# A change to a kernel

A Trainium2 kernel in raw Bass. Each change is traced through the code before it is run; then its result is given, and at the end why.

## The inputs

From the reference program:

~~~python
kernel_name = 'mk_conv_preact_d4_conv_nhwc1024_f3d105'
~~~

The reference program's inputs, by name, type and shape:

~~~text
x: float32 [4, 16, 16, 1024]
L0_conv_Wq: float32 [1024, 1024]
L0_conv_Wk: float32 [1024, 256]
L0_conv_Wv: float32 [1024, 256]
L0_conv_q_gamma: float32 [1024]
L0_conv_q_beta: float32 [1024]
L0_conv_q_mean: float32 [1024]
L0_conv_q_var: float32 [1024]
L0_conv_v_gamma: float32 [256]
L0_conv_v_beta: float32 [256]
L0_conv_v_mean: float32 [256]
L0_conv_v_var: float32 [256]
L0_conv_rel_pos_emb: float32 [31, 31, 256, 1]
L1_conv_Wq_lb: float32 [8, 64, 1024]
L1_conv_Wk_lb: float32 [8, 64, 1024]
L1_conv_Wv_lb: float32 [8, 64, 1024]
L1_conv_Wq_la: float32 [8, 64, 1024]
L1_conv_Wk_la: float32 [8, 64, 1024]
L1_conv_Wv_la: float32 [8, 64, 1024]
L1_conv_Wo: float32 [1024, 1024]
L2_conv_qkv_w: float32 [1024, 3072]
L2_conv_qkv_b: float32 [3072]
L2_conv_proj_w: float32 [1024, 1024]
L2_conv_proj_b: float32 [1024]
L2_conv_rel_pos_h: float32 [111, 64]
L2_conv_rel_pos_w: float32 [55, 64]
L3_conv_filters: float32 [3, 3, 1, 1]
L3_conv_core0: float32 [32, 4]
L3_conv_core1: float32 [64, 64]
L3_conv_core2: float32 [64, 64]
L3_conv_core3: float32 [4, 32]
L3_conv_bias: float32 [1024]
~~~

## The kernel

This version passes the check below. Parts that the changes do not touch are left out, as marked.

~~~python
from contextlib import ExitStack
import numpy as np
import concourse.bass as bass
from concourse import mybir
F32 = mybir.dt.float32
F32R = mybir.dt.float32r
BF16 = mybir.dt.bfloat16
ALU = mybir.AluOpType
ACT = mybir.ActivationFunctionType
AX = mybir.AxisListType.X
P = 128
B = 4
SIDE = 16
N = SIDE * SIDE
T = B * N
C = 1024
CK = C // P
HALF = 512
PAIRS = 8
# ... lines 20 to 29 left out
STAGES = ((1, 0), (1, 1), (2, 0), (2, 1))
ITEMS = len(STAGES) * PAIRS
SLOTS0 = 24
Q_BLOCKS = (0, 2, 4, 6, 1, 3, 5, 7)
# ... lines 34 to 44 left out
def build(nc, A, out):
    outer = ExitStack()
    with outer:
# ... lines 48 to 54 left out
        PS = outer.enter_context(nc.psum_tensor("PS", [P, 8, HALF], F32))
# ... lines 56 to 82 left out
        def carve(at, shape, dt=F32, base=arena_at):
            names[0] += 1
            t = nc.alloc_sbuf_tensor_at(f"part_{names[0]}", shape, dt, offset=base + 4 * at)
            return t[tuple(slice(None) for _ in shape)]
# ... lines 87 to 100 left out
        def half_blocks():
            at, n = {}, HB0
            def put(*keys):
                nonlocal n
                for key in keys:
                    at[key] = n
                    n += 1
            for layer in (1, 2):
                put(*((layer, kind, 0, half) for half in range(2) for kind in "VQ"))
                for j in range(PAIRS):
                    if j not in (0, PAIRS // 2):
                        put(*((layer, "Q", j, half) for half in range(2)))
                    put(*((layer, "K", j, half) for half in range(2)))
                    if j + 1 < PAIRS:
                        put(*((layer, "V", j + 1, half) for half in range(2)))
                    if j == PAIRS // 2 - 1:
                        put(*((layer, "Q", j + 1, half) for half in range(2)))
                    if j in (PAIRS // 2 - 1, PAIRS - 1):
                        second = j // (PAIRS // 2)
                        for o in range(CK):
                            halves = ((0, 1) if not second else ("again0", "again1")) if layer == 1 else (second,)
                            put(*((layer, "O", o, half) for half in halves))
            assert n == HB_TOTAL
            return at
        block_at = half_blocks()
        sources = [None] * CK + [CK + 2 * n + half for n in Q_BLOCKS for half in range(2)]
        slots = {}
        def take(key, layer, kind, number, halves=range(2)):
            for half in halves:
                slots[key, half] = len(sources)
                sources.append(block_at[layer, kind, number, half])
        def take_block(i, kind, halves=range(2)):
            take((i, kind), STAGES[i // PAIRS][0], kind, i % PAIRS, halves)
        for half, first in ((0, ((0, "Q"), (0, "K"), (1, "Q"))), (1, ((0, "Q"), (1, "Q"), (0, "K")))):
            for i, kind in first:
                take_block(i, kind, (half,))
        take_block(0, "V", (0,))
        for i in range(ITEMS):
            s, j = i // PAIRS, i % PAIRS
# ... lines 140 to 150 stand in the diff
            take((3, "O", o), 2, "O", o, (1,) if o < 6 else range(2))
        slot_of, turn_of, landed_at, before_it = [], [], [], []
        for n in range(len(sources)):
            slot = n % 2 if n < SLOTS0 else (n - SLOTS0) % 3
            earlier = [k for k in range(n) if slot_of[k] == slot]
            slot_of.append(slot)
# ... lines 157 to 162 left out
        def w_load(sp, n):
            if before_it[n] is not None:
# ... lines 165 to 172 left out
            for i, src in enumerate((of_v, of_k)):
                dst = raw[:, 2 * P * i:2 * P * i + 2 * P].rearrange("p (b n) -> p b n", b=2)
                sp.dma_start(dst, src).then_inc(w_landed[s], 16)
        def w_split(pool, n):
            raw, hi, lo = w_slot(n)
            pool.wait_ge(w_landed[slot_of[n]], landed_at[n])
            if before_it[n] is not None:
# ... lines 180 to 187 left out
        class Norm:
# ... lines 189 to 233 left out
            def y(self, eng, c, ytmp):
                i, h = self.batch(c), int(eng is nc.scalar)
# ... lines 236 to 238 left out
                for b in (2 * h, 2 * h + 1):
                    k = c * B + b
                    dst, src = ytmp[:, c % 2, b * N:(b + 1) * N], xT[:, c, b * N:(b + 1) * N]
                    scale, shift = coef[:, i, 0, k:k + 1], coef[:, i, 1, k:k + 1]
                    if h:
                        last = nc.scalar.activation(dst, src, ACT.Identity, bias=shift, scale=scale)
                    else:
                        last = nc.vector.tensor_scalar(dst, src, scale, shift, ALU.mult, ALU.add)
                last.then_inc(self.y_act if h else self.y_dve, 1)
            def rest(self, eng, c, ytmp):
                h = int(eng is nc.gpsimd)
# ... lines 250 to 276 left out
        class HalfNorm:
# ... lines 278 to 293 left out
            def image(self, t, c, b):
                at = (2 * (t % 2) + b) * N
# ... lines 296 to 316 left out
            def y(self, eng, t, c):
                b, g, done = (0, CK * t + c, self.y_act) if eng is nc.scalar else (1, CK * t + c, self.y_dve)
# ... lines 319 to 322 left out
                dst, k = self.ytmp[:, c % 2, b * N:(b + 1) * N], 2 * c + b
# ... lines 324 to 328 left out
                ins.then_inc(done, 1)
# ... lines 330 to 345 left out
def layer0(nc, A, outer, g):
    PS, xT, ident, identb, maskb, mv = (g[x] for x in ("PS", "xT", "ident", "identb", "maskb", "mv"))
    bn, bias, neghalf = (g[x] for x in ("bn", "bias", "neghalf"))
    sem, sb, carve, consts_in, x_in = (g[x] for x in ("sem", "sb", "carve", "consts_in", "x_in"))
# ... lines 350 to 418 left out
    def project_dve(dve):
# ... lines 420 to 487 left out
        def place_q(turn):
            for n in range(4 * turn, 4 * turn + 4):
                jp, j2, ph = Q_BLOCKS[n] // 4, Q_BLOCKS[n] // 2 % 2, Q_BLOCKS[n] % 2
                dve.wait_ge(q_tr, n + 1)
                for bank in range(2):
                    for h2 in range(2):
                        src = PS[64 * h2:64 * h2 + 64, 4 + bank, :].rearrange("p (c y x) -> p c y x", c=4, x=SIDE)
                        dst = Qs[64 * j2:64 * j2 + 64, jp:jp + 1, :]\
                            .rearrange("p a (x y g h) -> p (a g) y x h", x=SIDE, y=SIDE, h=2)[
                                :, 4 * bank:4 * bank + 4, 8 * ph:8 * ph + 8, :, h2]
                        last = nc.vector.tensor_copy(dst, src)
# ... lines 499 to 503 left out
    def project_act(act, in_between):
# ... lines 505 to 510 left out
        for i, (dst, at) in enumerate(((VT[:, 0, :], 0), (VT[:, 1, :], 2), (KT[:, 0, :], 4), (KT[:, 1, :], 6))):
# ... lines 512 to 515 left out
            src = PS[:, at:at + 2, :].rearrange("p a n -> p (a n)")
            if i < 2:
                ins = nc.scalar.activation(dst, src, ACT.Identity, bias=bns[:, 3, 8 + i:9 + i],
                                           scale=bns[:, 2, 8 + i:9 + i])
            else:
                dst = dst.rearrange("p (b j t) -> p b t j", b=B, j=4)
                src = src.rearrange("p (b t j) -> p b t j", b=B, j=4)
                ins = nc.scalar.activation(dst, src, ACT.Copy)
# ... lines 524 to 530 left out
        def evac_q(jp, some):
            for k in some:
                n = 4 * jp + k
                q, at = Q_BLOCKS[n], 2 * (k % 2)
                w_wait_used(act, 2 * n + 9)
                nc.scalar.activation(qT[:, k % 2, :], PS[:, at:at + 2, :].rearrange("p a n -> p (a n)"),
                                     ACT.Identity, bias=bns[:, 3, q:q + 1],
                                     scale=bns[:, 2, q:q + 1]).then_inc(q_evac, 1)
        for jp in range(2):
            for b in (2 * jp, 2 * jp + 1):
                exp_k(b)
            evac_q(jp, range(2))
            if jp:
                in_between()
            evac_q(jp, range(2, 4))
    def project_pe(pe, in_between):
# ... lines 547 to 581 left out
        def transpose_q(n, k):
            pe.wait_ge(q_evac, n + 1)
            pe.wait_ge(q_placed, n + 1)
            for tt in range(8):
                m = nc.tensor.transpose(PS[:, 4 + tt // 4, (tt % 4) * P:(tt % 4) * P + P],
                                        qT[:, k % 2, tt * P:tt * P + P], ident[:, :])
# ... lines 588 to 608 left out
def later_layers(nc, A, out, outer, g):
    PS, xT, XB, ident, identb, maskb, bias = (g[x] for x in ("PS", "xT", "XB", "ident", "identb", "maskb", "bias"))
    ttA, ttB, r2c, neghalf = (g[x] for x in ("ttA", "ttB", "r2c", "neghalf"))
    sem, sb, carve, norm, x_part = (g[x] for x in ("sem", "sb", "carve", "norm", "x_part"))
    w_load, w_split, w_slot, w_wait_used = (g[x] for x in ("w_load", "w_split", "w_slot", "w_wait_used"))
    w_used, w_ready, slot_of, slots = (g[x] for x in ("w_used", "w_ready", "slot_of", "slots"))
# ... lines 615 to 621 left out
    AT = carve(8192, [P, 2, B * HEADS0 * N])
    A2 = carve(0, [P, 2, SIDE, SIDE, SIDE], base=first_half)
    rows_of = {3: (0, SIDE // 2 - 1), 1: (0, SIDE), 2: (0, SIDE - 1), 0: (SIDE // 2, SIDE)}
    G = {1: carve(8192, [P, 16, N]), 0: carve(14336, [P, 8, N]),
         2: carve(0, [P, 15, N], base=second_half), 3: carve(3840, [P, 7, N], base=second_half)}
    windows = carve(12288, [P, 2, 4, 2, 8, SIDE])
    c0 = carve(5888, [TT, 8, 4, 4], base=second_half)
    c1 = carve(6016, [TT, 8, 2, 8], base=second_half)
    c2 = carve(6144, [TT, 8, 8, 8], base=second_half)
    c3 = carve(6656, [TT, 8, 4, 4], base=second_half)
    term = carve(6784, [TT, HALF], base=second_half)
    total = carve(7296, [TT, HALF], base=second_half)
    oh = carve(0, [P, CK, HALF], F32R)
# ... lines 635 to 645 stand in the diff
    own_rel = carve(22016, [P, 2, 4, 48])
# ... lines 647 to 653 stand in the diff
    Mh = carve(0, [P, CK, C], F32R, base=second_half)
    Ml = carve(10240, [P, CK, C], F32R)
    BD = [carve(at, [TT, 8, P], F32R) for at in (18432, 8192)]
    K = w_raw[:, 0, :].rearrange("p (a n) -> p a n", a=2)
    kt = w_raw[:, 1, :].rearrange("p (a n) -> p a n", a=2)
    Kh = w_hi[:, 0, :].rearrange("p (a n) -> p a n", a=2)
    Kl = w_hi[:, 1, :].rearrange("p (a n) -> p a n", a=2)
    taps = carve(0, [P, 9], base=g["apart_at"])
    near_x = carve(16, [P, 3, SIDE], base=g["apart_at"])
    near_y = carve(64, [P, 3, 2, SIDE], base=g["apart_at"])
    kx = carve(160, [P, 3, SIDE], base=g["apart_at"])
    kxt = carve(208, [P, 3, SIDE], base=g["apart_at"])
# ... lines 666 to 688 left out
    t_done = sem("t_done")
    p_out = [sem(f"p_out{a}") for a in range(2)]
    p_in = [sem(f"p_in{a}") for a in range(2)]
# ... lines 692 to 699 left out
    rel_sum = sem("rel_sum")
# ... lines 701 to 719 left out
    for t in rows_of:
        y0, y1 = rows_of[t]
        wide = HALF // (SIDE * (y1 - y0))
        for x in range(0, SIDE, wide):
            groups.append(("G", (t, x, wide)))
    def add_keys_groups(b, mc):
        groups.extend(("K", (b, mc, nh)) for nh in range(2))
# ... lines 727 to 738 left out
    quads = [(t, x0) for t in rows_of for x0 in range(0, SIDE, 4)]
# ... lines 740 to 743 left out
    def shifts(t):
        r = []
        for y in range(*rows_of[t]):
            for mc in range(2):
                first, last = max(8 * mc, y + 8 * t - 15), min(8 * mc + 7, y + 8 * t - 8, 15)
                if first <= last:
                    n, src, dst = SIDE * (last - first + 1), SIDE * (first - y + 15 - 8 * t), SIDE * (first - 8 * mc)
                    r.append((slice(src, src + n), y, slice(dst, dst + n), mc))
        return r
    SHIFTED = {t: 16 * len(shifts(t)) for t in rows_of}
    def shift(eng, t):
        evacuated(eng, max(i for i, (kind, d) in enumerate(groups) if kind == "G" and d[0] == t))
        for src, y, dst, mc in shifts(t):
            eng.dma_start(A2[dst, mc, y, :, :].rearrange("p x g -> p (x g)"), G[t][src, y - rows_of[t][0], :])\
                .then_inc(shifted[t], 16)
    def read_g():
        for i, (kind, d) in enumerate(groups):
            if kind == "G":
                t, x, wide = d
                y0, y1 = rows_of[t]
                rows = P if t < 3 else 7 * SIDE
                nc.vector.wait_ge(pe_group, i + 1)
                src = PS[0:rows, i % 8, 0:SIDE * wide * (y1 - y0)].rearrange("p (x y g) -> p y x g", x=wide, g=SIDE)
                dst = G[t][0:rows, :, :].rearrange("p y (x g) -> p y x g", g=SIDE)[:, :, x:x + wide, :]
                nc.vector.tensor_copy(dst, src).then_inc(dve_evac, 1)
# ... lines 769 to 782 left out
    def add_shifted(b, mc, nh):
        i = at_group["K", (b, mc, nh)]
# ... lines 785 to 788 left out
        dst = AT[:, mc, b * C:b * C + C].rearrange("p (h y x) -> p x y h", y=SIDE, x=SIDE)[:, 8 * nh:8 * nh + 8, :, :]
        src = PS[:, i % 8, :].rearrange("p (x y h) -> p x y h", x=8, y=SIDE)
        more = A2[:, mc, :, :, :].rearrange("p y x g -> p x y g")[:, 8 * nh:8 * nh + 8, :, HEADS0 * b:HEADS0 * b + HEADS0]
        nc.vector.tensor_tensor(dst, src, more, ALU.add).then_inc(dve_evac, 1)
    def lambda_pe(pe, some):
        for i in some:
# ... lines 795 to 798 left out
            if kind == "G":
# ... lines 800 to 805 left out
                rows, w = 8 if t < 3 else 7, SIDE * (y1 - y0)
                for x in range(x0, x0 + wide):
                    k = quads.index((t, x // 4 * 4))
                    pe.wait_ge(window_ready, k + 1)
                    for jp in range(2):
                        table = windows[:, k % 2, x % 4, jp, 0:rows, :].rearrange("p a b -> p (a b)")
                        m = nc.tensor.matmul(bank[0:rows * SIDE, (x - x0) * w:(x - x0) * w + w], table,
                                             Qs[:, jp, x * N + SIDE * y0:x * N + SIDE * y1], start=jp == 0, stop=jp == 1)
            elif kind == "K":
# ... lines 815 to 817 left out
                for jp in range(2):
                    rhs = Qs[:, jp, :].rearrange("p (x y g) -> p x y g", x=SIDE, y=SIDE)[
                        :, 8 * nh:8 * nh + 8, :, HEADS0 * b:HEADS0 * b + HEADS0]
                    m = nc.tensor.matmul(bank, ks[:, b, jp, mc * P:mc * P + P], rhs, start=jp == 0, stop=jp == 1)
            else:
                b, nh, vt = d
                if nh == vt == 0:
                    evacuated(pe, at_group["K", (b, 0, 1)])
# ... lines 826 to 877 left out
    def lambda_sp(sp):
        w_wait_used(sp, SLOTS0 - 1)
        for to, name in ((c0, "c0"), (c3, "c3")):
            sp.dma_start(to.rearrange("p a b c -> p (a b c)"), A[name].partition_broadcast(TT)).then_inc(cores_in, 16)
        for to, name in ((c1, "c1"), (c2, "c2")):
            sp.dma_start(to.rearrange("p a b c -> p (a b c)"), A[name]).then_inc(cores_in, 16)
# ... lines 884 to 886 left out
    def lambda_pool(pool):
# ... lines 888 to 891 left out
        def term_of_a(r, to):
            for a in range(4):
                o = to[:, 64 * a:64 * a + 64].rearrange("p (h o q) -> p h o q", h=2, o=4)
                i0 = c0[:, r, a, :].rearrange("p (h o q) -> p h o q", h=1, q=1).broadcast_to([TT, 2, 4, 8])
                i1 = c1[:, r, :, :].rearrange("p h (o q) -> p h o q", o=1).broadcast_to([TT, 2, 4, 8])
                last = nc.gpsimd.tensor_tensor(o, i0, i1, ALU.mult)
            return last
        def term_of_b(half):
            def term_of(r, to):
                for o2 in range(4):
                    o = to[:, 128 * o2:128 * o2 + 128].rearrange("p (o c q) -> p o c q", o=4, c=8)
                    i0 = c2[:, r, 4 * half + o2, :].rearrange("p (o c q) -> p o c q", o=1, q=1).broadcast_to([TT, 4, 8, 4])
                    i1 = c3[:, r, :, :].rearrange("p o (c q) -> p o c q", c=1).broadcast_to([TT, 4, 8, 4])
                    last = nc.gpsimd.tensor_tensor(o, i0, i1, ALU.mult)
# ... lines 906 to 930 left out
    def squares(i):
        return 4 if layer_of(i) == 2 else 3
    def prob_at(i, qt):
        return sum(hi - lo for lo, hi in spans(i)[:qt])
    S, PT, O, X = 2, 4, 6, 7
    REL = (X, 0)
    LO_KEYS = 2 * PAIRS
    LAST = ITEMS - 1
    def bank_of(i, kind):
        return {(0, "Q"): 0, (1, "Q"): 2, (0, "V"): O}.get((i, kind), {"Q": X, "K": 1, "V": 0}[kind])
# ... lines 941 to 948 stand in the diff
    def attention_pe(pe):
        def chunk_of(key, c, rhs, bank):
            n = slots[key, c // 4]
            _, hi, lo = w_slot(n)
            if c % 4 == 0:
# ... lines 954 to 959 left out
        def project(i, kind, chunks):
            if i == ITEMS:
                return
            s, h = i // PAIRS, STAGES[i // PAIRS][1]
            for c in chunks:
                if c == 0 and kind == "K" and i:
                    pe.wait_ge(k_hi, i)
                    pe.wait_ge(k_lo, i)
                if c == 0 and kind == "Q" and i > 1:
                    pe.wait_ge(q_hi, i)
                    pe.wait_ge(q_lo, i)
                    if i - 1 >= LO_KEYS:
                        pe.wait_ge(rel_evac, 2 * (i - 1 - LO_KEYS) + 2)
                if c == 0 and kind == "V" and i:
                    pe.wait_ge(v_turned, i)
                    if LO_KEYS <= i + 1 < ITEMS:
                        pe.wait_ge(rel_evac, 2 * (i + 1 - LO_KEYS) + 2)
                    if s and i % PAIRS == 1:
                        pe.wait_ge(sum_done, CK * s)
                if c == 0 and (i, kind) in ((0, "Q"), (0, "K"), (1, "Q"), (0, "V")):
                    evacuated(pe, len(groups) - 8 + bank_of(i, kind))
                if i % PAIRS == 0 and kind == "Q" or (i, kind) == (1, "Q"):
                    norm.ready(s, c)
                chunk_of((i, kind), c, lambda hl, c: x_part(hl, h, c), bank_of(i, kind))
        def scores(i, a):
# ... lines 985 to 991 left out
            for qt, (lo, hi) in enumerate(spans(i)):
                at = qt * N
                qs, cols = slice(a * N + qt * P, a * N + qt * P + P), slice(a * N + lo, a * N + hi)
                for k, (x, y) in enumerate(((qh[i % 2], kh), (qh[i % 2], kl), (ql[i % 2], kh))):
                    for hh in range(2):
                        rows = slice(64 * hh, 64 * hh + 64)
                        m = nc.tensor.matmul(PS[:, S + 2 * a + hh, at + lo:at + hi], x[rows, qs], y[rows, cols],
# ... lines 999 to 1001 left out
        def attend(i, a):
            pe.wait_ge(p_in[a], 16 * (i + 1))
# ... lines 1004 to 1010 left out
            n = squares(i)
            turned_p = probT[:, a, 0:8 * P * n // 4].rearrange("p (q h s j) -> p q h s j", q=4, h=2, s=n)
            if layer_of(i) == 2:
                for kt_ in range(2):
                    for hh in range(2):
                        rhs = turned_p[:, :, hh, kt_::2, :].rearrange("p q s j -> p s q j")
                        m = nc.tensor.matmul(PS[64 * hh:64 * hh + 64, O, a * N:a * N + N],
                                             v[:, 2 * a + kt_, 64 * hh:64 * hh + 64], rhs, start=kt_ == 0, stop=kt_ == 1)
            else:
# ... lines 1020 to 1022 left out
                for hh in range(2):
                    col = a * N + hh * P
                    for kt_, sq, width, to in ((whole, w_sq, N, col), (part, p_sq, P, col + p_col)):
                        for r in range(2):
                            rhs = turned_p[:, :, hh, sq, r::2].rearrange("p q s j -> p s q j")
                            m = nc.tensor.matmul(PS[64 * r:64 * r + 64, O, to:to + width // 2],
                                                 v[:, 2 * a + kt_, 64 * hh:64 * hh + 64], rhs,
                                                 start=kt_ == whole, stop=kt_ == part)
            m.then_inc(o_done, 1)
        def relative(i):
            if i == ITEMS or layer_of(i) == 1:
# ... lines 1034 to 1040 left out
            for tt in range(4):
                for k, (x, y) in enumerate(((qh[i % 2], rel_hi), (qh[i % 2], rel_lo), (ql[i % 2], rel_hi))):
                    for hh in range(2):
                        rows = slice(64 * hh, 64 * hh + 64)
                        to = PS[:, REL[hh], 64 * tt:64 * tt + 64].rearrange("p (t n) -> p t n", t=2)
                        m = nc.tensor.matmul(to, x[rows, tt * P:tt * P + P], y[rows, :, 32 * hh:32 * hh + 32],
                                             start=k == 0, stop=k == 2)
                        if (tt, k) == (3, 2):
                            m.then_inc(rel_done, 1)
        def out_block(s, o, chunks):
            for c in chunks:
                beside = 6 if s == 3 else 2
                if c == 0 and o >= beside:
                    pe.wait_ge(sum_done, CK * s + o - beside + 1)
                if c == 0 and s < 3 and o == 0:
                    pe.wait_ge(o_hi, PAIRS * (s + 1))
                    pe.wait_ge(o_lo, PAIRS * (s + 1))
                if c == 0 and s < 3 and o == 1:
                    pe.wait_ge(v_turned, PAIRS * (s + 1) + 1)
                if s == 3 and o == 0:
                    pe.wait_ge(o_hi, PAIRS * s + c + 1)
                    pe.wait_ge(o_lo, PAIRS * s + c + 1)
                if s == 3 and c == 0 and o == 0:
                    pe.wait_ge(k_hi, ITEMS)
                    pe.wait_ge(k_lo, ITEMS)
                if s == 3 and c == 0 and o == 1:
                    pe.wait_ge(rel_evac, 2 * (ITEMS - LO_KEYS))
                if s == 3 and c == 0 and 2 <= o < 5:
                    pe.wait_ge(p_exp, 4 * LAST + o - 1)
                if s == 3 and c == 0 and o == 5:
                    pe.wait_ge(v_turned, ITEMS)
                chunk_of((s, "O", o), c, lambda hl, c: (oh, ol)[hl][:, c, :], out_bank(s, o))
        def build_m(i):
            if i % 4 == 0:
                pe.wait_ge(bd_ready, i // 4 + 1)
            if i == 1:
                pe.wait_ge(o_hi, ITEMS)
                pe.wait_ge(o_lo, ITEMS)
            if i >= 2:
                pe.wait_ge(m_lo, i - 1)
            for s in range(2):
                m = nc.tensor.matmul(PS[:, M_BANKS[i % 2], s * 256:s * 256 + 256], BD[(i // 4) % 2][:, (2 * i + s) % 8, :],
                                     ttA[:, :], start=True, stop=True)
            m.then_inc(m_done, 1)
# ... lines 1085 to 1088 left out
        for c in range(4):
            project(0, "Q", range(c, c + 1))
            project(0, "K", range(c, c + 1))
            project(1, "Q", range(c, c + 1))
        project(0, "Q", range(4, CK))
        project(1, "Q", range(4, CK))
        project(0, "K", range(4, CK))
        project(0, "V", range(0, 4))
        score_block(0)
        project(1, "K", range(CK))
        project(0, "V", range(4, CK))
        project(2, "Q", range(CK))
# ... lines 1101 to 1133 stand in the diff
                build_m(k)
        for o in range(6, CK):
            for half in range(2):
                out_block(3, o, range(4 * half, 4 * half + 4))
                for k in M_AFTER[o, half]:
                    build_m(k)
    def attention_act(act):
        def take_v(i):
            act.wait_ge(v_in, 16 * (i + 1))
            if i:
                act.wait_ge(o_done, 2 * i)
            dst = v.rearrange("p t (b c) -> p t b c", b=4)
            nc.scalar.activation(dst, vB.rearrange("p (b t c) -> p t b c", b=4, t=4), ACT.Copy).then_inc(v_ready, 1)
        def exps(i, k):
            n = 4 * i + k
            act.wait_ge(p_max, n + 1)
            if n >= 2:
                act.wait_ge(t_done, n - 1)
            for qt, (lo, hi) in enumerate(spans(i)):
                at = prob_at(i, qt)
                last = nc.scalar.activation(prob[:, n % 2, at:at + hi - lo], PS[:, S + k, qt * N + lo:qt * N + hi],
                                            ACT.Exp, bias=nmax[:, k, qt:qt + 1], accum_out=psum_[:, k, qt:qt + 1])
            last.then_inc(p_exp, 1)
        def normalize(i, k):
            n = 4 * i + k
            act.wait_ge(p_exp, n + 1)
            act.wait_ge(p_rec, n + 1)
            for qt, (lo, hi) in enumerate(spans(i)):
                p = prob[:, n % 2, prob_at(i, qt):prob_at(i, qt) + hi - lo]
                last = nc.scalar.activation(p, p, ACT.Copy, scale=prec[:, k, qt:qt + 1])
            last.then_inc(p_norm, 1)
        def evac_q(i):
            if i == ITEMS:
                return
            product_done(act, (i, "Q"))
            if i >= 2:
                act.wait_ge(s_done, 4 * i - 4)
            if layer_of(i) == 1:
                nc.scalar.activation(qh[i % 2], PS[:, bank_of(i, "Q"), :], ACT.Copy).then_inc(q_hi, 1)
            else:
                if i > LO_KEYS:
                    act.wait_ge(rel_done, 2 * (i - LO_KEYS) - 2)
                nc.scalar.activation(qh[i % 2], PS[:, bank_of(i, "Q"), :], ACT.Identity,
                                     bias=bias[:, i % PAIRS:i % PAIRS + 1]).then_inc(q_hi, 1)
        def evac_relative(i):
            if i == ITEMS or layer_of(i) == 1:
                return
            if i > LO_KEYS:
                act.wait_ge(strips_out, 16 * (i - LO_KEYS))
            for hh in range(2):
                act.wait_ge(rel_done, 2 * (i - LO_KEYS) + hh + 1)
                nc.scalar.activation(all_rel[:, :, :, hh, :],
                                     PS[:, REL[hh], 0:4 * 64].rearrange("p (t a n) -> p t a n", t=4, a=2), ACT.Copy).then_inc(rel_evac, 1)
            strips_to_dram(act, i)
        def evac_k(i):
            if i == ITEMS:
                return
            product_done(act, (i, "K"))
            if layer_of(i) == 1:
                ins = nc.scalar.activation(kh, PS[:, bank_of(i, "K"), :], ACT.Copy, scale=SCALE)
            else:
                ins = nc.scalar.activation(kh, PS[:, bank_of(i, "K"), :], ACT.Identity, bias=bias[:, 8 + i % PAIRS:9 + i % PAIRS])
            ins.then_inc(k_hi, 1)
        def evac_o(i):
            s, j = i // PAIRS, i % PAIRS
            act.wait_ge(o_done, 2 * i + 2)
            if s and j == 0:
                product_done(act, (s - 1, "O", CK - 1))
            hi, src = o_parts(i)[0], o_source(i)
            if layer_of(i) == 1:
                ins = nc.scalar.activation(hi, src, ACT.Copy)
            else:
                ins = nc.scalar.activation(hi, src, ACT.Identity, bias=bias[:, 16 + j:17 + j])
            ins.then_inc(o_hi, 1)
        evac_q(0)
        evac_q(1)
# ... lines 1210 to 1240 stand in the diff
        src = PS[:, O, :]
        return src.rearrange("p (b r c) -> p b r c", b=2, c=CK) if layer_of(i) == 1 else src
    def o_parts(i):
        j = i % PAIRS
        if layer_of(i) == 1:
            return tuple(t.rearrange("p c (b j r) -> p b j r c", b=2, j=PAIRS)[:, :, j, :, :] for t in (oh, ol))
        return tuple(t[:, j, :] for t in (oh, ol))
    def attention_dve(dve):
        def maxima(i, k):
# ... lines 1250 to 1259 left out
            else:
                dve.wait_ge(rel_sum, n - 4 * LO_KEYS + 1)
                nc.vector.scalar_tensor_tensor(scores, scores, SCALE, both_rel[:, n % 2, :, :, :].rearrange("p a h w -> p (a h w)"),
                                               ALU.mult, ALU.add).then_inc(rel_added, 1)
                dve.wait_ge(rel_added, n - 4 * LO_KEYS + 1)
# ... lines 1265 to 1276 stand in the diff
            nc.vector.reciprocal(prec[:, k, :], psum_[:, k, :]).then_inc(p_rec, 1)
        def turn_values(i):
            product_done(dve, (i, "V"))
            if i:
                dve.wait_ge(v_ready, i)
            src = PS[:, bank_of(i, "V"), :].rearrange("p (t q c) -> p t q c", t=4, q=4)
            dst = vB.rearrange("p (q t c) -> p t q c", q=4, t=4)
            nc.vector.transpose(dst, src).then_inc(v_turned, 1)
        def rest_of_q(i):
            if i == ITEMS:
                return
            dve.wait_ge(q_hi, i + 1)
            if layer_of(i) == 1:
                ins = nc.vector.tensor_tensor(ql[i % 2], PS[:, bank_of(i, "Q"), :], qh[i % 2].bitcast(F32), ALU.subtract)
            else:
                ins = nc.vector.scalar_tensor_tensor(ql[i % 2], PS[:, bank_of(i, "Q"), :], bias[:, i % PAIRS:i % PAIRS + 1],
                                                     qh[i % 2].bitcast(F32), ALU.add, ALU.subtract)
            ins.then_inc(q_lo, 1)
        def rest_of_k(i):
            dve.wait_ge(k_hi, i + 1)
            if layer_of(i) == 1:
                ins = nc.vector.scalar_tensor_tensor(kl, PS[:, bank_of(i, "K"), :], SCALE, kh.bitcast(F32), ALU.mult, ALU.subtract)
            else:
                ins = nc.vector.scalar_tensor_tensor(kl, PS[:, bank_of(i, "K"), :], bias[:, 8 + i % PAIRS:9 + i % PAIRS],
                                                     kh.bitcast(F32), ALU.add, ALU.subtract)
            ins.then_inc(k_lo, 1)
        def sum_relative(i, k):
            if layer_of(i) == 1:
                return
            n, a, hh = 4 * i + k, k // 2, k % 2
            dve.wait_ge(strips_in[a], 16 * 4 * (i - LO_KEYS + 1))
            of_row, of_col = (own_rel[:, r, 2 * a:2 * a + 2, 32 * hh:32 * hh + SIDE] for r in range(2))
            of_row = of_row.rearrange("p a (h w) -> p a h w", w=1).broadcast_to([P, 2, SIDE, SIDE])
            of_col = of_col.rearrange("p a (h w) -> p a h w", h=1).broadcast_to([P, 2, SIDE, SIDE])
            if n >= 4 * LO_KEYS + 2:
                dve.wait_ge(rel_added, n - 4 * LO_KEYS - 1)
            nc.vector.tensor_tensor(both_rel[:, n % 2, :, :, :], of_row, of_col, ALU.add).then_inc(rel_sum, 1)
        def rest_of_o(i):
            dve.wait_ge(o_hi, i + 1)
            (hi, lo), src = o_parts(i), o_source(i)
            if layer_of(i) == 1:
                ins = nc.vector.tensor_tensor(lo, src, hi.bitcast(F32), ALU.subtract)
            else:
                b = 16 + i % PAIRS
                ins = nc.vector.scalar_tensor_tensor(lo, src, bias[:, b:b + 1], hi.bitcast(F32), ALU.add, ALU.subtract)
            ins.then_inc(o_lo, 1)
        def add_out(s, o):
            h = STAGES[s][1]
            product_done(dve, (s, "O", o))
# ... lines 1326 to 1332 left out
            dve.wait_ge(sum_done, CK * s + o + 1)
            norm.chunk_stats(s + 2, o)
        rest_of_q(0)
        rest_of_q(1)
        rest_of_k(0)
# ... lines 1338 to 1344 stand in the diff
            maxima(i, 0)
            maxima(i, 1)
            invert_sums(i, 0)
            sum_relative(i, 2)
            invert_sums(i, 1)
            turn_probs(i, 0)
            maxima(i, 2)
            turn_probs(i, 1)
            sum_relative(i, 3)
# ... lines 1354 to 1372 stand in the diff
                        stats_of(s - 1, o - 1)
# ... lines 1374 to 1389 stand in the diff
                    rest_of_m(dve, k)
                for k in (2 * o - 12, 2 * o - 11):
                    stats_of(3, k)
            add_out(3, o)
            for k in M_AFTER[o, 1]:
                rest_of_m(dve, k)
# ... lines 1396 to 1398 left out
    def strips_to_dram(sp, i):
        buf, done = i % 2, i - LO_KEYS
        sp.wait_ge(rel_evac, 2 * done + 2)
        whole = strips[buf].rearrange("(t p) n -> p t n", p=P)
        sp.dma_start(whole, all_rel[:, :, :, :, :].rearrange("p t a b n -> p t (a b n)")).then_inc(strips_out, 16)
# ... lines 1404 to 1431 stand in the diff
            sp.wait_ge(v_in, 16 * (i - 1))
        for b in range(4):
            to = bass.AP(values.tensor, (i % 2) * P * 4 * P + P * b, [[4 * P, 32], [32 * 4 * P, 4], [1, P]])
            sp.dma_start(to, vB[32 * b:32 * b + 32, :].rearrange("p (q r) -> p q r", q=4)).then_inc(v_out, 16)
# ... lines 1436 to 1443 stand in the diff
            if n == slots[(1, "K"), 0]:
                product_done(sp, (0, "Q"))
                sp.dma_start(rel, A["rel"].rearrange("a p n -> p a n")).then_inc(tables_in, 16)
                sp.dma_start(taps, A["taps"].partition_broadcast(P)).then_inc(consts3, 16)
# ... lines 1448 to 1471 stand in the diff
            w_split(pool, n)
            if n == slots[(1, "K"), 0] + 4:
                pool.wait_ge(tables_in, 16)
                flat, hi, lo = (x.rearrange("p a n -> p (a n)") for x in (rel, rel_hi, rel_lo))
                nc.gpsimd.tensor_copy(hi, flat).then_inc(tables_hi, 1)
# ... lines 1477 to 1483 stand in the diff
            if n == slots[(3, "O", 0), 1]:
                masked_factor(pool, 1)
            if n == slots[(3, "O", 3), 1]:
                masked_factor(pool, 2)
            if n == slots[(3, "O", 5), 1]:
                masked_factor(pool, 3)
        norm.power(5)
    def masked_factor(pool, i):
# ... lines 1492 to 1494 left out
        if i == 1:
            pool.wait_ge(s_done, 4 * ITEMS)
# ... lines 1497 to 1504 left out
        src = PS[:, M_BANKS[i % 2], :].rearrange("p (b k a) -> p b k a", b=2, k=CK)
# ... lines 1506 to 1508 left out
        src, hi, _ = m_views(i)
        nc.scalar.activation(hi, src, ACT.Copy).then_inc(m_hi, 1)
    def rest_of_m(dve, i):
        dve.wait_ge(m_hi, i + 1)
        src, hi, lo = m_views(i)
        nc.vector.tensor_tensor(lo, src, hi.bitcast(F32), ALU.subtract).then_inc(m_lo, 1)
    def x3(hl, b, c, at):
        cols = slice((b % 2) * N + at, (b % 2) * N + at + P)
        return norm.out(4 + b // 2, hl, c)[:, cols]
    def u_view(hl, b, tt, oh_):
        cols = slice((b % 2) * N + tt * P, (b % 2) * N + tt * P + P)
        whole = XB[:, 0, hl, :, :] if b < 2 else norm.last[:, hl, :, :]
        return whole[:, 4 * oh_:4 * oh_ + 4, cols]
    def last_pe(pe):
        pe.wait_ge(m_lo, 16)
        def channel_product(b):
            for tt in range(2):
                for half in range(2):
                    bank = 2 * tt + half
# ... lines 1528 to 1531 left out
                    for c in range(CK):
                        if b == 2 and bank == 0:
                            norm.ready(5, c)
                        for k, (hl, w) in enumerate(((0, Mh), (0, Ml), (1, Mh))):
                            m = nc.tensor.matmul(PS[:, bank, :], x3(hl, b, c, tt * P), w[:, c, half * HALF:half * HALF + HALF],
                                                 start=c == k == 0, stop=c == CK - 1 and k == 2)
                    m.then_inc(u_done, 1)
        def convolution(b):
            for op in range(4):
# ... lines 1541 to 1547 left out
                for s in range(2):
                    o = 2 * op + s
                    for tt in range(2):
                        for k, (hl, w) in enumerate(((0, Kh), (1, Kh), (0, Kl))):
                            m = nc.tensor.matmul(PS[:, 4 + i % 4, s * N:s * N + N], x3(hl, b, o, tt * P), w[:, tt, :],
                                                 start=tt == 0 and k == 0, stop=tt == 1 and k == 2)
# ... lines 1554 to 1559 left out
    def last_act(act):
        def normalize(chunks):
            for c in chunks:
                norm.y(nc.scalar, 5, c)
                norm.head(5, c)
        normalize(range(0, 3))
# ... lines 1566 to 1578 left out
        for b in range(B):
            for tt in range(2):
                act.wait_ge(u_done, 4 * b + 2 * tt + 2)
                for half in range(2):
                    nc.scalar.activation(u_view(0, b, tt, half), PS[:, 2 * tt + half, :].rearrange("p (c n) -> p c n", c=4),
                                         ACT.Copy).then_inc(u_hi, 1)
                if b == 0:
                    normalize(range(3, 6) if tt == 0 else range(6, CK))
# ... lines 1587 to 1589 left out
    def last_dve(dve):
        norm.group_stats(5)
        norm.coefficients(5)
        def normalize(chunks):
            for c in chunks:
                norm.y(nc.vector, 5, c)
                norm.rest(5, c)
        normalize(range(0, 3))
# ... lines 1598 to 1603 left out
        for b in range(B):
            for i in range(4):
                tt, half = i // 2, i % 2
                dve.wait_ge(u_hi, 4 * b + i + 1)
                nc.vector.tensor_tensor(u_view(1, b, tt, half), PS[:, i, :].rearrange("p (c n) -> p c n", c=4),
                                        u_view(0, b, tt, half).bitcast(F32), ALU.subtract).then_inc(u_lo, 1)
                if b == 0 and half:
                    normalize(range(3, 6) if tt == 0 else range(6, CK))
# ... lines 1612 to 1614 left out
    def last_pool(pool):
        pool.wait_ge(consts3, 48)
        product_done(pool, (3, "O", CK - 1))
        step = Count(k_step)
        for dx in range(3):
            to = kxt if dx else kx
# ... lines 1621 to 1627 left out
        for dy in range(3):
            to = (kt if dy else K).rearrange("p t (y x) -> p t y x", y=SIDE)
# ... lines 1630 to 1638 left out
        nc.gpsimd.tensor_tensor(Kl, K, Kh.bitcast(F32), ALU.subtract).then_inc(k_ready, 1)
# ... lines 1640 to 1770 left out
~~~

## The check

Each version is built for the chip and then run in the instruction-level simulator with its race detector on. The run must end, and the outputs must be finite and agree with the reference within bounds. A version can fail by a data race, a semaphore race, a deadlock, NaN or inf, wrong values, a read of memory that it has not written, or a refusal by the build. The simulator fills memory that was never written with NaN and refuses most reads of bytes that still belong to an earlier tile.

## Change 1, to the kernel above

~~~diff
--- before.py
+++ after.py
@@ -140,11 +140,11 @@
             if i + 1 < ITEMS:
                 take_block(i + 1, "K")
             take_block(i, "V", range(0 if i else 1, 2))
+            if i + 2 < ITEMS:
+                take_block(i + 2, "Q")
             if s and j == 0:
                 for o in range(CK):
                     take((s - 1, "O", o), STAGES[s - 1][0], "O", o)
-            if i + 2 < ITEMS:
-                take_block(i + 2, "Q")
             for o in {ITEMS - 2: (0,), ITEMS - 1: (1, 2, 3, 4, 5)}.get(i, ()):
                 take((3, "O", o), 2, "O", o, (0,))
         for o in range(CK):
@@ -635,11 +635,11 @@
     ol = carve(4096, [P, CK, HALF], F32R)
     kh, kl = (carve(8192 + HALF * i, [P, HALF], F32R) for i in range(2))
     qh, ql = ([carve(at + HALF * i, [P, HALF], F32R) for at in (9216, 10240)] for i in range(2))
-    both_rel = carve(12288, [P, 2, 2, SIDE, SIDE])
+    both_rel = carve(14848, [P, 2, 2, SIDE, SIDE])
     v = carve(19968, [P, 4, P])
     vB = carve(13312, [P, 4 * P])
     prob = carve(13824, [P, 2, 2 * N])
-    probB = [carve(at, [P, 4 * N]) for at in (14848, 11264)]
+    probB = carve(11264, [P, 8 * N])
     rel = carve(15872, [P, 2, 64])
     rel_hi, rel_lo = (carve(16000 + P * i, [P, 2, 64], F32R) for i in range(2))
     all_rel = carve(19456, [P, 4, 2, 2, 32])
@@ -647,7 +647,7 @@
     strips = nc.dram_tensor("strips", (2, HALF, P), F32).ap()
     probT = carve(16384, [P, 2, 4 * N])
     values = nc.dram_tensor("values", (2, P, 4 * P), F32).ap()
-    turned = nc.dram_tensor("turned", (2, 2, P, 4 * N), F32).ap()
+    turned = nc.dram_tensor("turned", (2, P, 8 * N), F32).ap()
     nmax = sb(outer, "nmax", [P, 4, 2])
     psum_ = sb(outer, "psum", [P, 4, 2])
     prec = sb(outer, "prec", [P, 4, 2])
@@ -941,8 +941,8 @@
     LAST_OUT = (1, X, S, S + 1, S + 2, 0)
     def out_bank(s, o):
         return LAST_OUT[o % 6] if s == 3 else (O, 0)[o % 2]
-    M_AFTER = {(5, 0): (0, 1), (0, 1): (2,), (1, 1): (3, 4), (2, 1): (5,), (3, 1): (6, 7), (4, 1): (8,),
-               (5, 1): (9, 10), (6, 0): (11, 12), (6, 1): (13,), (7, 0): (14, 15), (7, 1): ()}
+    M_AFTER = {(0, 1): (0, 1), (1, 1): (2, 3), (2, 1): (4,), (3, 1): (5, 6), (4, 1): (7, 8), (5, 1): (9,),
+               (6, 0): (10, 11), (6, 1): (12, 13), (7, 0): (14, 15), (7, 1): ()}
     M_BANKS = (S + 3, O)
     def product_done(eng, key):
         w_wait_used(eng, slots[key, 1])
@@ -1101,33 +1101,32 @@
         for i in range(1, LAST - 1):
             score_block(i)
             project(i + 1, "K", range(CK))
+            project(i, "V", range(CK))
             attend(i - 1, 0)
             attend(i - 1, 1)
-            project(i, "V", range(CK))
+            project(i + 2, "Q", range(CK))
             if i % PAIRS == 0:
                 s = i // PAIRS - 1
                 for o in range(CK):
                     out_block(s, o, range(CK))
-            project(i + 2, "Q", range(CK))
         i = LAST - 1
         score_block(i)
         project(LAST, "K", range(CK))
+        project(i, "V", range(CK))
         attend(i - 1, 0)
         attend(i - 1, 1)
-        project(i, "V", range(CK))
         scores(LAST, 0)
         scores(LAST, 1)
         out_block(3, 0, range(0, 4))
         project(LAST, "V", range(CK))
+        for o in (1, 2):
+            out_block(3, o, range(0, 4))
         attend(i, 0)
         attend(i, 1)
-        for o in range(1, 5):
+        for o in (3, 4, 5):
             out_block(3, o, range(0, 4))
         attend(LAST, 0)
         attend(LAST, 1)
-        out_block(3, 5, range(0, 4))
-        for k in M_AFTER[5, 0]:
-            build_m(k)
         for o in range(6):
             out_block(3, o, range(4, CK))
             for k in M_AFTER[o, 1]:
@@ -1210,31 +1209,31 @@
         evac_k(0)
         for i in range(ITEMS):
             j, s = i % PAIRS, i // PAIRS
-            if i:
+            if i and (i < PAIRS or j != 1):
                 evac_q(i + 1)
-                if i < LAST:
-                    take_v(i - 1)
             exps(i, 0)
             exps(i, 1)
             normalize(i, 0)
             normalize(i, 1)
+            if 0 < i < LAST:
+                take_v(i - 1)
             evac_relative(i + 1)
+            exps(i, 2)
+            normalize(i, 2)
             if i == LAST:
                 take_v(i - 1)
-            exps(i, 2)
-            normalize(i, 2)
             exps(i, 3)
-            if i and j == 0:
-                evac_o(i - 1)
             normalize(i, 3)
             evac_k(i + 1)
-            if j:
-                evac_o(i - 1)
             if 1 <= j <= 4:
                 for c in (2 * j - 2, 2 * j - 1):
                     norm.y(nc.scalar, s + 1, c)
                 for c in (2 * j - 2, 2 * j - 1):
                     norm.head(s + 1, c)
+            if i:
+                evac_o(i - 1)
+            if i and j == 0:
+                evac_q(i + 2)
         take_v(LAST)
         evac_o(LAST)
     def o_source(i):
@@ -1265,12 +1264,12 @@
                 last = nc.vector.tensor_reduce(nmax[:, k, :], scores.rearrange("p (a n) -> p a n", a=2), AX, ALU.max, negate=True)
             last.then_inc(p_max, 1)
         def turn_probs(i, k):
-            n, a, hh, m = 4 * i + k, k // 2, k % 2, squares(i)
+            n, m = 4 * i + k, squares(i)
             dve.wait_ge(p_norm, n + 1)
             if i:
-                dve.wait_ge(p_out[a], 64 * i)
+                dve.wait_ge(p_out[0], 64 * i)
             src = prob[:, n % 2, 0:P * m].rearrange("p (s b j) -> p b s j", s=m, b=4)
-            dst = probB[a][:, 0:2 * P * m].rearrange("p (b h s j) -> p b h s j", b=4, h=2, s=m)[:, :, hh, :, :]
+            dst = probB[:, 0:4 * P * m].rearrange("p (b a s j) -> p b a s j", b=4, a=4, s=m)[:, :, k, :, :]
             nc.vector.transpose(dst, src).then_inc(t_done, 1)
         def invert_sums(i, k):
             dve.wait_ge(p_exp, 4 * i + k + 1)
@@ -1338,7 +1337,7 @@
         norm.group_stats(1)
         for i in range(ITEMS):
             s, j = i // PAIRS, i % PAIRS
-            if i:
+            if i and (i < PAIRS or j != 1):
                 rest_of_q(i + 1)
             sum_relative(i, 0)
             sum_relative(i, 1)
@@ -1354,19 +1353,17 @@
             invert_sums(i, 2)
             maxima(i, 3)
             turn_probs(i, 2)
-            if i and j == 0:
-                rest_of_o(i - 1)
             if i == LAST:
                 turn_values(i)
             invert_sums(i, 3)
             turn_probs(i, 3)
             if i < LAST:
                 rest_of_k(i + 1)
-            if j:
-                rest_of_o(i - 1)
             if i < LAST:
                 turn_values(i)
             if i and j == 0:
+                rest_of_o(i - 1)
+                rest_of_q(i + 2)
                 for o in range(CK):
                     add_out(s - 1, o)
                     if o:
@@ -1374,16 +1371,16 @@
                 stats_of(s - 1, CK - 1)
                 norm.aggregate(s + 1, range(CK), 16)
                 norm.group_stats(s + 1)
-            if j == 0:
+            if j == 1:
                 norm.coefficients(s + 1)
             if 1 <= j <= 4:
                 for c in (2 * j - 2, 2 * j - 1):
                     norm.y(nc.vector, s + 1, c)
                 for c in (2 * j - 2, 2 * j - 1):
                     norm.rest(s + 1, c)
+            if j:
+                rest_of_o(i - 1)
         rest_of_o(LAST)
-        for k in M_AFTER[5, 0]:
-            rest_of_m(dve, k)
         for o in range(CK):
             if o >= 6:
                 for k in M_AFTER[o, 0]:
@@ -1404,28 +1401,33 @@
     def strips_from_dram(sp, i):
         buf, done = i % 2, i - LO_KEYS
         sp.wait_ge(strips_out, 16 * (done + 1))
-        if done:
-            sp.wait_ge(rel_sum, 4 * done)
         for tt in range(4):
+            if done and tt % 2 == 0:
+                sp.wait_ge(rel_sum, 4 * done - 2 + tt)
             at = buf * HALF * P + tt * P * P + 15
             for k, first, steps in ((0, at - 8 * (tt % 2), (SIDE * P - 1, P)), (1, at + 64, (SIDE * P, P - 1))):
                 near = bass.AP(strips.tensor, first, [[steps[0], 8], [steps[1], SIDE], [1, 48]])
                 sp.dma_start(own_rel[:, k, tt, :], near).then_inc(strips_in[tt // 2], 16)
-    def probs_to_dram(sp, i, a):
+    def probs_to_dram(sp, i, a=None):
         run = 2 * squares(i) * 32
-        sp.wait_ge(t_done, 4 * i + 2 * a + 2)
+        sp.wait_ge(t_done, 4 * i + (2 if a == 0 else 4))
         if i >= 2:
-            sp.wait_ge(p_in[a], 16 * (i - 1))
+            sp.wait_ge(p_in[1 if a is None else a], 16 * (i - 1))
         for q in range(4):
-            to = bass.AP(turned.tensor, ((i % 2) * 2 + a) * P * 4 * N + q * run, [[4 * N, 32], [32 * 4 * N, 4], [1, run]])
-            src = probB[a][32 * q:32 * q + 32, 0:4 * run].rearrange("p (b r) -> p b r", b=4)
-            sp.dma_start(to, src).then_inc(p_out[a], 16)
+            row = probB[32 * q:32 * q + 32, 0:8 * run].rearrange("p (b r) -> p b r", b=4)
+            at, w = (0, 2 * run) if a is None else (a * run, run)
+            to = bass.AP(turned.tensor, (i % 2) * P * 8 * N + 2 * q * run + at, [[8 * N, 32], [32 * 8 * N, 4], [1, w]])
+            sp.dma_start(to, row[:, :, at:at + w]).then_inc(p_out[a or 0], 16)
     def probs_from_dram(sp, i, a):
-        w = 8 * squares(i) * 32
-        sp.wait_ge(p_out[a], 64 * (i + 1))
+        run = 2 * squares(i) * 32
+        if i == LAST and a:
+            sp.wait_ge(p_out[1], 64)
+        else:
+            sp.wait_ge(p_out[0], 64 * (i + 1))
         if i:
             sp.wait_ge(o_done, 2 * i - 1 + a)
-        sp.dma_start(probT[:, a, 0:w], turned[i % 2, a, :, 0:w]).then_inc(p_in[a], 16)
+        src = bass.AP(turned.tensor, (i % 2) * P * 8 * N + a * run, [[8 * N, P], [2 * run, 4], [1, run]])
+        sp.dma_start(probT[:, a, 0:4 * run].rearrange("p (q r) -> p q r", q=4), src).then_inc(p_in[a], 16)
     def values_to_dram(sp, i):
         sp.wait_ge(v_turned, i + 1)
         if i >= 2:
@@ -1436,8 +1438,8 @@
     def values_from_dram(sp, i):
         sp.wait_ge(v_out, 64 * (i + 1))
         sp.dma_start(vB, values[i % 2, :, :]).then_inc(v_in, 16)
-    PROBS_AT = [slots[(i + 1, "K"), 0] + 8 if i < LAST else slots[(i, "V"), 1] + 6 for i in range(ITEMS)]
-    VALUES_AT = [slots[(i, "V"), 1] + 6 for i in range(ITEMS)]
+    STRIPS_AT = [slots[(i + 1, "K"), 1] if i < LAST else slots[(i, "V"), 0] for i in range(ITEMS)]
+    PROBS_AT = [slots[(i + 1, "V"), 1] for i in range(LAST - 1)] + [slots[(3, "O", 1), 0], slots[(3, "O", 5), 0]]
     def attention_sp(sp):
         for n in range(SLOTS0 + 2, len(sources)):
             w_load(sp, n)
@@ -1448,24 +1450,24 @@
                 sp.dma_start(near_x.rearrange("p a b -> p (a b)"), A["near_x"]).then_inc(consts3, 16)
                 sp.dma_start(near_y.rearrange("p a b c -> p (a b c)"), A["near_y"]).then_inc(consts3, 16)
             for i in range(ITEMS):
-                if i >= LO_KEYS and n == slots[(i, "K"), 0] + 6:
+                if i >= LO_KEYS and n == STRIPS_AT[i]:
                     strips_from_dram(sp, i)
                 if n == PROBS_AT[i] and i < LAST:
-                    probs_to_dram(sp, i, 0)
-                    probs_to_dram(sp, i, 1)
+                    probs_to_dram(sp, i)
+                    values_to_dram(sp, i)
                 if n == PROBS_AT[i] + 1 and i < LAST:
                     probs_from_dram(sp, i, 0)
-                if n == PROBS_AT[i] + (2 if i < LAST - 1 else 1) and i < LAST:
                     probs_from_dram(sp, i, 1)
-                if n == VALUES_AT[i]:
-                    values_to_dram(sp, i)
-                if n == VALUES_AT[i] + 1 and i < LAST:
+                if n == PROBS_AT[i] + 2 and i < LAST:
                     values_from_dram(sp, i)
-            if n == VALUES_AT[LAST]:
+            if n == PROBS_AT[LAST]:
                 probs_to_dram(sp, LAST, 0)
+            if n == PROBS_AT[LAST] + 1:
+                values_to_dram(sp, LAST)
+                probs_to_dram(sp, LAST, 1)
+                probs_from_dram(sp, LAST, 0)
                 values_from_dram(sp, LAST)
-                probs_from_dram(sp, LAST, 0)
-                probs_to_dram(sp, LAST, 1)
+            if n == PROBS_AT[LAST] + 2:
                 probs_from_dram(sp, LAST, 1)
     def attention_pool(pool):
         for n in range(SLOTS0 + 2, len(sources)):
@@ -1477,7 +1479,7 @@
                 pool.wait_ge(tables_hi, 1)
                 nc.gpsimd.tensor_tensor(lo, flat, hi.bitcast(F32), ALU.subtract).then_inc(tables_ready, 1)
             for s in range(4):
-                if n == (slots[(PAIRS * s + 2, "Q"), 0] + 3 if s else slots[(2, "Q"), 0]):
+                if n == (slots[(PAIRS * s + 1, "V"), 0] if s else slots[(2, "Q"), 0]):
                     norm.power(s + 1)
             if n == slots[(ITEMS - 1, "Q"), 0]:
                 masked_factor(pool, 0)
~~~

### Trace

1. Hunks in order.
   - Source order: Q(i+2) now comes before the stage's O blocks.
   - `both_rel` moves to 14848. `probB` becomes one [P, 8N] tile at 11264. `turned` becomes (2, P, 8N).
   - `M_AFTER` is rescheduled.
   - PE: V moves before attend, Q before the out blocks, and the tail out blocks are reordered.
   - ACT: `evac_q`, `take_v`, `evac_o` move.
   - `turn_probs` takes one destination and waits only `p_out[0]`.
   - DVE: `rest_of_q`, `rest_of_o`, `coefficients` move.
   - SP: strips, probabilities and values are issued at new slots. `rel_sum` is waited in halves.
   - Pool: `norm.power` moves to slot (8s+1, "V").

2. Space, in words. `probB` takes 11264 to 13312, `vB` 13312 to 13824, `prob` 13824 to 14848, `both_rel` 14848 to 15872, and `rel` starts at 15872. They touch but do not overlap. qh and ql end at 11264. Ml (10240 to 18432) overlaps `probB`. Its first write follows `build_m(0)`, which PE issues after attend(31,1). That attend waits `p_in[1]`, whose DMA waited `p_out[1]` at 64, and attend(31,0) covers `p_out[0]` at 2048. So the reads of `probB` have finished.

3. Layout. In layer 2, m=4 and run=256. `dst` is (b a s j) with a=4 and m*32=128 each, so a row part is 512 = 2*run, four of them 2048. DRAM column = 2*q*run + a*run + r. The load reads [[8N,P],[2*run,4],[1,run]] into (q r), and attend reads (q h s j) of 1024. In layer 1, m=3, run=192, and 8*run=1536 fits. The order is the one attend expects.

4. Does one pair of semaphores still cover the probabilities? Four DMAs add 64 to `p_out[0]` per item. `turn_probs(i)` waits 64*i, and loads wait 64*(i+1). At 31, half 0 adds 64 to `p_out[0]` and half 1 adds 64 to `p_out[1]`, waited as 64. While half 0 drains, `turn_probs(31,2)` writes columns of k=2, disjoint from k=0 and 1, and its wait for 1984 was met already by the wait at k=0.

5. `probs_to_dram(i)` with a=None waits only `p_in[1]` at 16*(i-1), yet it overwrites both halves of `turned[i%2]`. Can the half-0 load of i-2 still be reading? DMA completion is not FIFO. However, it needs `t_done` at 4i+4, which needs scores(i), which PE issues after attend(i-2,0). That attend waited `p_in[0]` at 16*(i-1). Closed through PE.

6. Queries. ACT evacuates Q0, Q1, then Q2 to Q8 at items 1 to 7, Q9 at the top of item 8, Q10 at its end, none at item 9, then Q11 at item 10. DVE matches. `evac_q(10)` waits `s_done` 36, so scores(8) has left qh[0]. project(10,"Q") waits `q_hi` and `q_lo` at 10, supplied at the top of item 8. No cycle.

7. Values. `take_v(i-1)` now precedes `evac_relative(i+1)` on ACT, and V(i) on PE waits `rel_evac` for i+1 once i is 15 or more. `values_from_dram(i-1)` follows `w_load` of Q(i+2) half 1, three slots after V(i) half 0. If that load waited for V(i) half 0 to be used, ACT, SP and PE would wait in a ring. The deciding lines 165 to 172 are left out. `w_split` carries its own `before_it` wait, and SP adds `product_done(sp, (0, "Q"))` at (1,"K"). Both would be redundant if the load waited for use, so the load most likely waits only for the split of the old raw data. The split of V(i) half 0 depends on earlier work, and the ring does not form on that reading.

8. Strips. K(i+1) half 1 comes after Q(i+1) half 1, where `values_from_dram(i-2)` is issued. The wait 4*done-2 means the two sums of a=0 of the previous item, and 4*done all of them; each precedes the matching overwrite of `own_rel`. At V(31) half 0 the loop issues values 29 before strips 31, so ACT can reach `strips_to_dram(31)`.

9. Tail. Slots run O0, V31, V31, O1 to O5 (half 0), then half 1. PE follows V31, O1, O2, attend 30, O3 to O5, attend 31. Probabilities 30 leave at O1 and return at O2, values 30 return at O3, whose slot is three after V31 half 1. Probabilities 31 leave at O5 and O0 half 1, and the last load is at O1 half 1. out_block(3,2) waits `p_exp` 125, which needs scores(31), already issued. out_block(3,5) waits `v_turned` 32, whose turn needs `take_v(30)`, fed by O3. Each wait has an earlier supplier.

10. `M_AFTER` lists 0 to 15 once and in order. build_m(4) needs the second factor, from (3,"O",0); build_m(8) needs the third, from (3,"O",3); build_m(12) needs the fourth, from (3,"O",5). Banks 5 and 6 stay apart from `LAST_OUT`. `rest_of_m` on DVE follows the same table.

11. Out blocks. Formerly `rest_of_q(18)` came after `add_out(1,7)` on DVE; now it comes before. relative(18) writes bank 0, which holds O block 7. A `q_lo` wait no longer implies that `add_out` has read bank 0. Does another wait cover it? V(17) has `sum_done` CK*s, but the place of `relative` and its waits (lines 1034 to 1040, 1085 to 1088) are left out. The printed bank waits are explicit elsewhere, so this remains a risk and not a finding.

12. Norm. `power(s+1)` on Pool sits at V(8s+1) half 0 and the group statistics end DVE item 8s; the O splits precede it. `coefficients` at j==1 still comes before DVE's `norm.y`, and ACT's `norm.y` follows `evac_k`, which DVE needs first. No ring.

13. Weighing: no printed line yields a certain fault. The riskiest new access is the store over `turned`, closed by attend's `p_in[0]` wait ahead of scores(i). The remaining doubts are a bank 0 race at relative(18) and the load wait of step 7. The forecast is a pass with moderate confidence.

Verdict before the run: it passes the check (chance of passing: 62 in 100).

### Result

The version passed the check.

## Why change 1 passed

A near version deadlocked:

~~~text
DeadlockException: Deadlock detected!
simulate(): machine quiescent with 12 timeline(s) still parked — deadlock:
  Core 0: DVE waits for ACT, ACT waits for DVE.
  Core 0: DVE is stuck at I-8150 (StreamTranspose, kernel.py:1283): v_ready_153 (Sem166) is 30 and must be >= 31. ACT I-5204 (Activation, kernel.py:1145) would add 1, but comes 3 instructions after I-5200, where ACT is stuck; 1 more instruction would add to it.
  Core 0: ACT is stuck at I-5200 (Activation, kernel.py:1162): p_rec_162 (Sem175) is 127 and must be >= 128. DVE I-8152 (Reciprocal, kernel.py:1276) would add 1, but comes 1 instruction after I-8150, where DVE is stuck.
[cut]
~~~

From that version to this one:

~~~diff
--- before.py
+++ after.py
@@ -1221,4 +1221,6 @@
             exps(i, 2)
             normalize(i, 2)
+            if i == LAST:
+                take_v(i - 1)
             exps(i, 3)
             normalize(i, 3)
@@ -1229,6 +1231,4 @@
                 for c in (2 * j - 2, 2 * j - 1):
                     norm.head(s + 1, c)
-            if i == LAST:
-                take_v(i - 1)
             if i:
                 evac_o(i - 1)
~~~

The tight place is the last item, i = 31, between ACT and DVE. DVE runs `turn_values(31)` before `invert_sums(i, 3)`. `turn_values` overwrites `vB` and so waits `v_ready` at 31, which only `take_v(30)` on ACT supplies. `invert_sums(31, 3)` brings `p_rec` to 128, and `normalize(31, 3)` on ACT waits for it. ACT must therefore issue `take_v(30)` before `normalize(i, 3)`. This version does so, with `if i == LAST:` / `take_v(i - 1)` between `normalize(i, 2)` and `exps(i, 3)`.

The near version put those two lines after the norm steps. Its message shows the ring. DVE I-8150 has `v_ready` at 30 and needs 31. ACT I-5200 has `p_rec` at 127 and needs 128. Each supplier, I-5204 and I-8152, is queued behind its own engine's stuck instruction.

The early `take_v(30)` is itself fed. It waits `v_in` at 496 and `o_done` at 60, from the SP load at (3,"O",3) half 0 and from `attend(29, 1)`. Neither needs `normalize(31, 3)`. The deciding rule comes from the code and the message: each queue runs in order, so a supplier must not stand behind a wait that depends on it.

The trace in hindsight. The forecast was right. Step 9 came nearest: it tied `v_turned` 32 to `take_v(30)`. It closed with "Each wait has an earlier supplier" without setting `take_v(30)` against `normalize(31, 3)` and `invert_sums(31, 3)`, so the real ring was not tested. Step 7 guessed at the load wait in left-out lines, and step 11 rested on the unprinted place of `relative`. The clean run shows no ring in the first and no reported bank 0 race in the second under the simulator; it settles nothing about the chip.

To carry over. When a copy that frees a buffer moves within one engine's item, list that engine's later waits and the other engine's order for the same item, above all in a last item whose order differs. The copy must precede any wait whose supplier stands behind the buffer's reuse.
